# A change to a kernel

A Trainium2 kernel in raw Bass. Each change is traced through the code before it is run; then its result is given, and at the end why.

## The inputs

From the reference program:

~~~python
kernel_name = 'mk_xattn_ffn_d2_seqx_r4_72fc23'
~~~

The reference program's inputs, by name, type and shape:

~~~text
x: float32 [4, 512, 256]
ctx_1024: float32 [4, 512, 256]
L0_xattn_Wq: float32 [256, 256]
L0_xattn_bq: float32 [256]
L0_xattn_Wk: float32 [256, 256]
L0_xattn_bk: float32 [256]
L0_xattn_Wv: float32 [256, 256]
L0_xattn_bv: float32 [256]
L0_xattn_Wo: float32 [256, 256]
L0_xattn_bo: float32 [256]
L0_ffn_W_up: float32 [1024, 256]
L0_ffn_W_down: float32 [256, 1024]
L0_ffn_W_q: float32 [512, 256]
L0_ffn_keys: float32 [4, 64, 2, 64]
L0_ffn_down_embed: float32 [1024, 256]
L0_ffn_up_embed: float32 [1024, 256]
L1_xattn_Wq: float32 [256, 256]
L1_xattn_Wk: float32 [256, 256]
L1_xattn_Wv: float32 [256, 256]
L1_ffn_ln_gamma: float32 [256]
L1_ffn_ln_beta: float32 [256]
L1_ffn_gate_w: float32 [8, 256]
L1_ffn_w1: float32 [8, 512, 256]
L1_ffn_w2: float32 [8, 256, 512]
~~~

## The kernel

This version passes the check below. Parts that the changes do not touch are left out, as marked.

~~~python
from collections import namedtuple
from contextlib import ExitStack
import numpy as np
import concourse.bass as bass
from concourse import mybir
ALU = mybir.AluOpType
ACT = mybir.ActivationFunctionType
AX = mybir.AxisListType.X
F32 = mybir.dt.float32
F32R = mybir.dt.float32r
F16 = mybir.dt.float16
U32 = mybir.dt.uint32
P = 128
B, T, D = 4, 512, 256
TT, KC = T // P, D // P
H, DH = 16, 16
HG = 4
NG = H // HG
NU = NG * TT
NPAIR = H // 2
SCALE = DH ** -0.5
BIAS, UNITS = 0.1, 10
HALF = 64
BROW = 3 * DH
NB = 2 * TT
MROW = BROW + NB
# ... lines 27 to 32 stand in the diff
NE = 1024
EC = NE // P
RH, NK, RD = 4, 64, 64
# ... lines 36 to 38 left out
NTL = B * TT
FRONT, YBANK = 6, 7
RING, KEEP = 3, (3, 3, 2, 3)
# ... lines 42 to 50 left out
TAB = {"expert": (0, ME), "upto": (ME, (ME - 1) * ME), "tile": (ME + (ME - 1) * ME, NTILE)}
# ... lines 52 to 55 left out
def shape_constants():
    k = np.arange(T)
    rows = np.zeros((NB + 1, 2, T), np.float32)
# ... lines 59 to 64 left out
    rows[NB, 0] = 1
# ... lines 66 to 74 left out
    def put(name, value):
        at, n = TAB[name]
# ... lines 77 to 83 left out
    return {
# ... lines 85 to 87 left out
        "c_rows": rows,
        "c_sel": sel.reshape(2 * NK, -1),
    }
# ... lines 91 to 100 stand in the diff
        steps = {}
        def add(U, kind, b, i):
            nonlocal n
            by = "a" if kind in EMPTIED_BY_ACT else "d"
            count[by] += 1
            job = Job(n, kind, b, i, by, count[by])
# ... lines 107 to 121 stand in the diff
            scores = [("s", V // NU, 4 * (V % NU) + i) for i in range(4)] if V < LASTU else []
            for kind, b, i in scores[:2] + extra + scores[2:]:
                add(U, kind, b, i)
            if U >= 6 and U % 4 == 2 and U - 6 < LASTU:
                add(U, "ot", (U - 6) // NU, (U - 6) % NU // 4)
# ... lines 127 to 130 left out
def front_order():
    order = [("xt", 0, 0), ("xt", 1, 0), ("sim", 0, 0), ("sim", 1, 0), ("T", 0, 0)]
    for s in range(NTL + 3):
        if 0 <= s - 3 < NTL:
            order += [("at", s - 3, 0), ("at", s - 3, 1)]
        if s + 2 < NTL:
# ... lines 137 to 152 stand in the diff
        self.eng, self.sem, self.k = eng, sem, 0
    def __call__(self, ins):
        ins.then_inc(self.sem, 1)
        self.k += 1
    def wait(self):
        self.eng.wait_ge(self.sem, self.k)
def build(nc, a, out):
    ctx = ExitStack()
    with ctx:
        sb = lambda name, shape, dt=F32: ctx.enter_context(nc.sbuf_tensor(name, shape, dt))
        sem = lambda name: ctx.enter_context(nc.semaphore(name))
        rows = nc.dram_tensor("qk_rows", (2, B, 4, 3, P, T), F32, kind="Internal").ap()
# ... lines 165 to 169 left out
        wq, wk, wv = [[w_first[:, i], sb(f"w{name}1", [P, KC, D])] for i, name in enumerate("qkv")]
# ... lines 171 to 178 left out
        ident = sb("ident", [P, P])
# ... lines 180 to 185 left out
        x_tok = sb("x_tok", [P, B, TT, D])
        on = sb("on", [P, TT, D])
# ... lines 188 to 192 left out
        mv = sb("mv", [P, B, TT, 2])
        rstd = sb("rstd", [P, B, TT])
# ... lines 195 to 208 left out
        eb = lambda name, shape, dt=F32: early.enter_context(nc.sbuf_tensor(name, shape, dt))
        sq = eb("sq", [P, NPAIR, T], F32R)
        sk = eb("sk", [P, NPAIR, T], F32R)
        pt = eb("pt", [P, 8, T])
        v_aug = eb("v_aug", [P, 2, TT, H, 32])
        hl = eb("hl", [P, 4, 2, T], F32R)
        ctxT = eb("ctxT", [P, 2, KC, T])
        xnT = eb("xnT", [P, KC, T])
# ... lines 217 to 223 left out
        wdown_e = eb("wdown_e", [P, KC, NE])
        wup_e = eb("wup_e", [P, EC, D])
        wff1 = eb("wff1", [P, KC, FF])
        wff2 = eb("wff2", [P, FC, D])
        xs = eb("xs", [P, 2, KC, T], F32R)
# ... lines 229 to 236 left out
        rowz = sb("rowz", [NB + 1, T])
# ... lines 238 to 281 left out
        simcat = [xnT[:, i, :] for i in range(2)]
# ... lines 283 to 297 stand in the diff
        wst_hl = [wst[:, i].rearrange("p (w i n) -> p w i n", w=2, i=2) for i in range(2)]
# ... lines 299 to 304 left out
        st_wq = moe_w[0:RD, 0, :].rearrange("p (a d) -> p a d", d=D)
# ... lines 306 to 312 stand in the diff
        pairs = {item: n for n, item in enumerate(ring_order())}
        order4 = ring_order()
        pair_of = lambda item: ps[:, 2 + 2 * (pairs[item] % 2):4 + 2 * (pairs[item] % 2), :].rearrange("p a t -> p (a t)")
        s_x = [sem(f"x_in{b}") for b in range(B)]
        s_ctx = [sem(f"ctx_in{i}") for i in range(2)]
        s_wqk = sem("qk_weights_in"); s_w = sem("weights_in"); s_late = sem("late_weights_in"); s_ci = sem("consts_in")
# ... lines 319 to 323 left out
        s_job = sem("job_psum"); s_jd = sem("job_emptied_dve"); s_ja = sem("job_emptied_act")
        s_hi = sem("qk_high"); s_dw = sem("rows_written"); s_ld = [sem(f"stack_in{g}") for g in range(NG)]
        s_mr = [sem(f"max_rows_in{i}") for i in range(2)]
        s_st = sem("scoresT_psum"); s_e = sem("probs_ready")
        s_pv = sem("pv_psum"); s_near = sem("near_bias_applied"); s_nr = sem("near_bias_ready"); s_oT = sem("o_copied"); s_xb = sem("x_plus_bo"); s_res = sem("residual_added")
        s_v1 = sem("ln1_var"); s_d1 = sem("ln1_sd"); s_n1 = sem("ln1_out"); s_wh = sem("weights_hi"); s_wl = sem("weights_split")
        s_front = sem("front_psum"); s_fe = sem("front_emptied"); s_xsl = sem("x_split")
        s_top = sem("top8_ready"); s_small = sem("top8_exp"); s_rz = sem("top8_sum"); s_cl = sem("clamped_pairs"); s_wc = sem("clamped_weight")
# ... lines 332 to 339 stand in the diff
        s_lnv3 = sem("ln3_var"); s_lnd3 = sem("ln3_sd"); s_rs3 = sem("ln3_rstd"); s_ln3 = sem("ln3_out")
        s_gm = sem("gate_shifted"); s_ge = sem("gate_exp"); s_pick = sem("experts_picked")
        s_row = sem("sim_rows_ready"); s_rows = sem("expert_rows_known"); s_sent = [sem(f"rows_sent{i}") for i in range(2)]
        s_tile = sem("tile_tables"); s_xr = [sem(f"tile_in{i}") for i in range(3)]
        s_t1 = sem("tile_turned"); s_xh = sem("tile_hi"); s_xl = sem("tile_split")
# ... lines 345 to 355 left out
        def _(sp):
            def load_ctx(L, b):
                if L == 0 and b >= 2:
# ... lines 359 to 371 stand in the diff
            def load_stacks(L, b, g):
                if b:
                    sp.wait_ge(s_st, 2 * (LASTU * L + NU * (b - 1) + 4 * g + 3) + 2)
# ... lines 375 to 401 stand in the diff
                    for b in range(B):
# ... lines 403 to 410 stand in the diff
                            load_ctx(L, b + 2)
# ... lines 412 to 435 left out
            for b in range(1, B):
# ... lines 437 to 443 stand in the diff
            xg_rows = xg.rearrange("(p k) w -> p k w", p=P)
            for i in range(4):
# ... lines 446 to 455 stand in the diff
            for e in range(4, ME):
# ... lines 457 to 477 left out
        def _(pool):
            fills = [(eps[:], EPS), (ones[:], 1.0), (v_aug[:], 0.0), (v_aug[:, :, :, :, DH:DH + 1], 1.0),
                     (ones16[:], 1.0), (zero[:], 0.0), (gw[:, :, ME:ME + 1], 1.0 / D)]
            for i, (dst, value) in enumerate(fills):
                if i:
# ... lines 483 to 490 stand in the diff
                if L == 0:
# ... lines 492 to 543 left out
                        split_out(e)
# ... lines 545 to 550 stand in the diff
                pool.wait_ge(s_rz, n + 1)
                if n >= RING:
                    pool.wait_ge(s_wc, n - RING + 1)
                own(pool.tensor_tensor(e64[:, r], exm[:, r].unsqueeze(3).broadcast_to([P, RH, 8, 8]),
                                       ex[:, r, 1:2 * RH:2, :].unsqueeze(2).broadcast_to([P, RH, 8, 8]), ALU.mult))
# ... lines 556 to 563 left out
            pool.wait_ge(s_wl, 1)
            for s in range(NTL + 2):
                if s < NTL:
                    pool.wait_ge(s_pm, RH * s + 1)
                if s >= 2:
# ... lines 569 to 577 stand in the diff
                pool.dma_start(wexp[:, at_e + i * n:at_e + (i + 1) * n].bitcast(F32), wx[e, :, i * n:(i + 1) * n]).then_inc(s_wx[e], 16)
# ... lines 579 to 622 left out
        def _(act):
# ... lines 624 to 652 left out
            def attention(L):
                for job in table[L]["first"]:
                    empty(L, job)
                if L == 0:
                    act.activation(near[:], st_dist, ACT.Exp, scale=-BIAS).then_inc(s_nr, 1)
# ... lines 658 to 663 stand in the diff
                        if U > 5:
                            act.wait_ge(s_job, at[L, "ot", (U - 9) // NU, (U - 9) % NU // 4].n + 1)
                        act.copy(oT[:], ps[:, OBANK, :]).then_inc(s_oT, 1)
# ... lines 667 to 692 left out
            def front_copy(dst, item, func=ACT.Copy):
                act.wait_ge(s_front, front[item] + 1)
                act.activation(dst, ps[:, FRONT, :], func).then_inc(s_fe, 1)
# ... lines 696 to 709 left out
            def expand(n, h):
                act.wait_ge(s_S, RH * n + h + 1)
                if h == 0:
                    act.wait_ge(s_top, n + 1)
                if n >= KEEP[h]:
                    act.wait_ge(*((s_sum, 3 * (n - KEEP[h]) + {2: 1, 0: 2, 1: 3}[h]) if h < 3
                                  else (s_front, front["at", n - KEEP[h], 1] + 1)))
                if (n, h) == (2, 3):
                    act.wait_ge(s_wl, 2)
                act.activation(weight(n, h), pair_of(("S", n, h)), ACT.Exp, bias=negm[:, n % RING, h:h + 1]).then_inc(s_pe, 1)
            def small_exp(n):
# ... lines 721 to 729 stand in the diff
                    act.wait_ge(s_rz, n + 1)
                act.activation(weight(n, h), weight(n, h), ACT.Silu, scale=rz[:, n % RING, h:h + 1]).then_inc(s_w4, 1)
            def clamped_silu(n):
                act.wait_ge(s_cl, n + 1)
                flat = e64[:, n % RING].rearrange("p h i j -> p (h i j)")
                act.activation(flat, flat, ACT.Silu, scale=hdc[:, n % RING:n % RING + 1], accum_out=wc[:, n:n + 1]).then_inc(s_wc, 1)
# ... lines 736 to 738 left out
            def sqrt2(i, sl):
                act.wait_ge(s_v2, i + 1)
                act.activation(sd[:, sl, :], mv[:, sl, :, 1], ACT.Sqrt, bias=eps[:]).then_inc(s_d2, 1)
# ... lines 742 to 747 left out
            act.copy(ff1s[0], wff1[:]).then_inc(s_wh, 1)
            sim_copy(0)
            sqrt1(1, slice(3 * TT, NTL))
# ... lines 751 to 788 stand in the diff
                if j >= 2:
                    act.wait_ge(s_up, j - 1)
                act.copy(xhl[:, j % 2, 0, :], ps[:, j % 2, 0:D]).then_inc(s_xh, 1)
# ... lines 792 to 818 left out
        def _(pe):
            def bank_free(job):
                if job.n >= 3:
                    last = inorder[job.n - 3]
                    pe.wait_ge({"a": s_ja, "d": s_jd}[last.by], last.done)
            def extra(L, job, part):
# ... lines 825 to 892 left out
            def values(L, U):
                b, u = divmod(U, NU)
                g, c = divmod(u, TT)
                Ug = LASTU * L + U
                if L == 0:
# ... lines 898 to 904 stand in the diff
                for j in range(HG):
                    ins = pe.matmul(ps[32 * j:32 * j + 32, OBANK, :], v_aug[:, b % 2, c, HG * g + j, :],
# ... lines 907 to 936 left out
            def attention(L):
                if L == 0:
                    pe.wait_ge(s_wqk, 16 * 5)
                    pe.wait_ge(s_ci, 16 * NCI)
# ... lines 941 to 947 stand in the diff
                if L == 0:
# ... lines 949 to 954 stand in the diff
                    keys = 0 <= U < LASTU
# ... lines 956 to 981 left out
            def front_free(item):
                n = front[item]
                if n:
                    pe.wait_ge(s_fe, n)
                    kind, m, _ = order6[n - 1]
                    if kind == "xt":
# ... lines 988 to 993 stand in the diff
                    kind, m, h = order4[i - 2]
                    pe.wait_ge(*((s_fs, m + 1) if kind == "ff" else (s_pm, RH * m + h + 1)))
# ... lines 996 to 1016 left out
            def hidden(n):
                pe.wait_ge(s_wl, 1)
                pe.wait_ge(s_xsl, n // 2 + 1)
                if n:
                    pe.wait_ge(s_u, RH * n)
                tok = slice((n % 2) * P, (n % 2 + 1) * P)
                for j in range(2):
                    for k in range(KC):
                        ins = products(ps[:, j, :], lambda i: xst[n // 2 % 4][:, i, k, tok], lambda i: downs[i][:, k, 512 * j:512 * (j + 1)],
                                       k == 0, k == KC - 1)
                ins.then_inc(s_hd, 1)
            def logits(n, h):
                dst = pair_free(("S", n, h))
                if h == 0:
                    pe.wait_ge(s_tl, n + 1)
                for j in range(2):
                    for i in range(2):
                        ins = pe.matmul(dst[:, j, :], turned[n % 2][:, i, h * P:(h + 1) * P], sel[:, NX * YK * j:NX * YK * (j + 1)], start=(i == 0), stop=(i == 1))
                ins.then_inc(s_S, 1)
            def turn_weights(n, i):
                front_free(("at", n, i))
                pe.wait_ge(s_sum, 3 * n + 3)
                for c in range(4):
                    ins = pe.transpose(ps[:, FRONT, c * P:(c + 1) * P], weight(n, 3)[:, (4 * i + c) * P:(4 * i + c + 1) * P], ident[:])
                ins.then_inc(s_front, 1)
            def add_experts(n, cs):
                for c in cs:
                    if c % 4 == 0:
                        pe.wait_ge(s_fe, front["at", n, c // 4] + 1)
                    ins = pe.matmul(ps[:, YBANK, (n % 2) * D:(n % 2 + 1) * D], accT[:, c * P:(c + 1) * P], wup_e[:, c, :],
                                    start=False, stop=True, skip_group_check=True)
                    if c == EC - 1:
                        ins.then_inc(s_yu, 1)
            def ff_up(g):
                dst = pair_free(("ff", g, 0))
                pe.wait_ge(s_wl, 2)
                for r in range(4):
                    f = 4 * (g % 2) + r
                    for k in range(KC):
                        ins = products(dst[:, r // 2, 2 * P * (r % 2):2 * P * (r % 2 + 1)], lambda i: ff1s[i][:, k, f * P:(f + 1) * P],
                                       lambda j: xst[g // 2 % 4][:, j, k, :], k == 0, k == KC - 1)
                ins.then_inc(s_f, 1)
            def ff_down(g, i):
                if i == 0:
                    pe.wait_ge(s_fs, g + 1)
                if g % 2 == 0 and i == 0 and g:
                    pe.wait_ge(s_x2, g // 2)
# ... lines 1064 to 1070 stand in the diff
            attention(0)
            pe.wait_ge(s_jd, at[0, "wo", B - 1, 1].done)
            pe.wait_ge(s_late, 16 * 8)
            pe.wait_ge(s_sel, 1)
            turn_norm(0)
            turn_norm(1)
# ... lines 1077 to 1114 stand in the diff
                if j >= 2:
                    pe.wait_ge(s_xl, j - 1)
                for k in range(KC):
                    ins = pe.transpose(ps[:, j % 2, k * P:(k + 1) * P], xr[:, j % 3, k * P:(k + 1) * P], ident[:])
# ... lines 1119 to 1159 left out
        def _(dve):
# ... lines 1161 to 1168 left out
            def empty(L, job):
# ... lines 1170 to 1172 left out
                if job.kind == "s":
                    v, r = divmod(i, 4)
                    n = NG * (B * L + b) + v // 4
                    col = 8 * (r % 2) + 4 * (v // 2 % 2) + 2 * (v % 2) + r // 2
                    dve.tensor_reduce(negmax[:, n % 2, col:col + 1], src, AX, ALU.max, negate=True).then_inc(s_jd, 1)
# ... lines 1178 to 1184 stand in the diff
                    n = NG * (B * L + b) + i
                    if n >= 2:
                        dve.wait_ge(s_mr[n % 2], 32 * (n // 2))
                    dve.tensor_copy(m_sb[:, n % 2, :], src[0:HG * TT, 0:P]).then_inc(s_jd, 1)
# ... lines 1189 to 1202 left out
                if job.kind == "wo":
# ... lines 1204 to 1206 left out
                    dve.tensor_tensor(dst, src, dst, ALU.add).then_inc(s_jd, 1)
            def attention(L):
                for job in table[L]["first"]:
                    if job.by == "d":
                        empty(L, job)
# ... lines 1212 to 1217 stand in the diff
                    if L == 0 and U >= 26 and U % NU == 10 and U < 26 + 3 * NU:
                        b = (U - 26) // NU
                        dve.wait_ge(s_jd, at[0, "wo", b, 1].done)
                        ins = stats(TT * b, x_tok[:, b], mv1[:, TT * b:TT * (b + 1)])
# ... lines 1222 to 1227 left out
                    if L == 1 and U >= 21 and U % NU == 5 and U < 21 + LASTU:
# ... lines 1229 to 1231 left out
                        if b == B - 1:
                            dve.wait_ge(s_rs3, B)
                            dve.wait_ge(s_sent[b % 2], 16 * 2 * TT)
# ... lines 1235 to 1242 stand in the diff
            def ln3_variance(b):
                dve.wait_ge(s_res, NG * (b + 1))
                if b:
                    dve.wait_ge(s_ln3, TT * b)
                own_wait(stats(0, x_tok[:, b], mv3))
# ... lines 1248 to 1349 left out
            stats(0, x_tok[:, 0], mv[:, 0]).then_inc(s_lnv, 1)
            dve.wait_ge(s_wqk, 16 * 5)
# ... lines 1352 to 1358 stand in the diff
            attention(0)
            def norm1(p):
                if p:
                    dve.wait_ge(s_front, front["xt", p - 1, 0] + 1)
# ... lines 1363 to 1369 left out
            def turned_low(n):
                dve.wait_ge(s_fe, front["T", n, 0] + 1)
                dve.tensor_tensor(turned[n % 2][:, 1], ps[:, FRONT, :], turned[n % 2][:, 0].bitcast(F32), ALU.subtract).then_inc(s_tl, 1)
# ... lines 1373 to 1403 left out
            def mask(n, h):
                dve.wait_ge(s_pe, RH * n + h + 1)
                w = weight(n, h)
                dve.scalar_tensor_tensor(out=w, in0=pair_of(("S", n, h)), scalar=thr[:, n % RING, h:h + 1], in1=w, op0=ALU.is_ge, op1=ALU.mult).then_inc(s_pm, 1)
            def times_hidden(n, h):
                w = weight(n, h)
                if h == 0:
                    dve.wait_ge(s_hd, n + 1)
                    own(dve.tensor_copy(hdc[:, n % RING:n % RING + 1], ps[:, 1, 511:512]))
                dve.wait_ge(s_pm, RH * n + h + 1)
                dve.tensor_tensor(w, ps[:, 0:2, :].rearrange("p a t -> p (a t)"), w, ALU.mult).then_inc(s_u, 1)
            def norms8(n):
                r = n % RING
                dve.wait_ge(s_small, n + 1)
                own(dve.tensor_reduce(zz[:], ex[:, r, 2 * RH:3 * RH, :], AX, ALU.add))
                own(dve.tensor_tensor(exm[:, r], ex[:, r, 0:2 * RH:2, :], ixg[:, r], ALU.mult))
                own.wait()
                own(dve.reciprocal(rz[:, r], zz[:]))
                own.wait()
                own(dve.tensor_tensor(exm[:, r], exm[:, r], rz[:, r].unsqueeze(2).broadcast_to([P, RH, 8]), ALU.mult))
                own.wait()
                dve.sem_inc(s_rz, 1)
            def add_pair(p):
# ... lines 1427 to 1432 left out
                for i in range(2):
                    own(dve.scalar_tensor_tensor(out=x_tok[:, b, t + i, :], in0=last_up[:], scalar=wc[:, 2 * p + i:2 * p + i + 1], in1=x_tok[:, b, t + i, :],
                                                 op0=ALU.mult, op1=ALU.add))
                own.wait()
                for i in range(2):
                    own(dve.bn_stats(st6[:, 2 * p + i, :], x_tok[:, b, t + i, :]))
# ... lines 1439 to 1445 stand in the diff
                dve.wait_ge(s_d2, i + 1)
                dve.reciprocal(rstd[:, sl, :], sd[:, sl, :]).then_inc(s_r2, 1)
# ... lines 1448 to 1450 left out
            dve.wait_ge(s_jd, at[0, "wo", B - 1, 1].done)
            norm1(0)
            x_low(0)
            norm1(1)
# ... lines 1455 to 1491 stand in the diff
                dve.wait_ge(s_xh, j + 1)
                dve.tensor_tensor(xhl[:, j % 2, 1, :], ps[:, j % 2, 0:D], xhl[:, j % 2, 0, :].bitcast(F32), ALU.subtract).then_inc(s_xl, 1)
            def gelu_low(j):
                dve.wait_ge(s_gh, j + 1)
                dve.tensor_tensor(ghl[:, j % 2, 1, :], ps[:, 4 + j % 2, :], ghl[:, j % 2, 0, :].bitcast(F32), ALU.subtract).then_inc(s_gl, 1)
# ... lines 1497 to 1517 left out
def layout(i):
# ... lines 1519 to 1522 left out
    order = np.array([(2 * e + s) * DH + ch for s in range(2) for ch in range(DH) for e in range(NPAIR)])
# ... lines 1524 to 1544 left out
~~~

## The check

Each version is built for the chip and then run in the instruction-level simulator with its race detector on. The run must end, and the outputs must be finite and agree with the reference within bounds. A version can fail by a data race, a semaphore race, a deadlock, NaN or inf, wrong values, a read of memory that it has not written, or a refusal by the build. The simulator fills memory that was never written with NaN and refuses most reads of bytes that still belong to an earlier tile. The race detector takes semaphore waits and drains, with what follows from them, as order. Queue order serves between TensorE's matmuls and transposes, except in the row-tile case below; on another engine it does not order a compute instruction's write after an earlier compute instruction's read, whatever the distance. It also counts as data races, when nothing orders them, two engines on one PSUM bank and 32-partition quadrant, reads included; two matmuls from different row tiles of one tiling mode into one bank and quadrant; and two Pool instructions in which different Q7 cores both read or both write the same 16 partitions, the cores being counted from each operand's start partition. A wait on an engine's compute instruction covers its earlier compute instructions. Most reads of SBUF or PSUM bytes last written under another tensor's name are refused, padding included.

## Change 1, to the kernel above

~~~diff
--- before.py
+++ after.py
@@ -27,6 +27,7 @@
 LEAD = 7
 LASTU = B * NU
 JBANK = (0, 1, 7)
+EARLY = (0, 1, 3)
 OBANK = 6
 FF = 1024
 FC = FF // P
@@ -91,10 +92,12 @@
 Job = namedtuple("Job", "n kind b i by done")
 EMPTIED_BY_ACT = ("xt", "v", "on", "gt")
 PREPARE = {-22: ("xt", 0), -21: ("xt", 1), -20: ("k", 0), -17: ("k", 1), -16: ("q", 0), -15: ("q", 1), -13: ("v", 0), -12: ("v", 1)}
+PREPARE_SECOND = {-20: ("k", 0), -18: ("k", 1), -17: ("xt", 0), -16: ("xt", 1), -15: ("q", 0), -14: ("q", 1), -13: ("v", 0), -12: ("v", 1)}
 FINISH = {21: ("on", 0), 22: ("on", 1), 23: ("wo", 0), 24: ("wo", 1)}
 ROUTE = {25: ("gt", 0), 26: ("gt", 1), 27: ("gl", 0), 29: ("rk", 0)}
 FIRST = (("k", 0), ("k", 1), ("xt", 0), ("xt", 1), ("q", 0), ("q", 1), ("v", 0), ("v", 1))
 STEPS = (range(-LEAD, LASTU + 9), range(-LEAD, LASTU + 16))
+prepared = lambda L, b: PREPARE_SECOND if L and b == 1 else PREPARE
 def attention_jobs():
     n, count, table, at = 0, {"a": 0, "d": 0}, [], {}
     for L in range(2):
@@ -107,15 +110,17 @@
             at[L, kind, b, i] = job
             steps.setdefault(U, []).append(job)
             n += 1
-        for kind, i in FIRST:
+        steps["first"] = []
+        for kind, i in FIRST if L == 0 else ():
             add("first", kind, 0, i)
         for U in STEPS[L]:
             steps.setdefault(U, [])
             V = U + LEAD
             extra = []
             for b in range(B):
-                if b and U - NU * b in PREPARE:
-                    extra.append((PREPARE[U - NU * b][0], b, PREPARE[U - NU * b][1]))
+                prepare = prepared(L, b)
+                if b and U - NU * b in prepare:
+                    extra.append((prepare[U - NU * b][0], b, prepare[U - NU * b][1]))
                 late = (FINISH, ROUTE)[L]
                 if U - NU * b in late:
                     extra.append((late[U - NU * b][0], b, late[U - NU * b][1]))
@@ -137,16 +142,20 @@
             order.append(("sim", s + 2, 0))
         if s % 2 and (s + 3) // 2 < NTL // 2:
             order.append(("xt", (s + 3) // 2, 0))
+        if s in (13, 14):
+            order.append(("k", 0, s - 13))
+        if s == 15:
+            order += [("v", 0, 0), ("v", 0, 1), ("cx", 0, 0), ("cx", 0, 1), ("q", 0, 0), ("q", 0, 1)]
         if s + 1 < NTL:
             order.append(("T", s + 1, 0))
     return order
 def ring_order():
     order = []
-    for s in range(NTL + 2):
+    for s in range(NTL + 1):
         if s < NTL:
             order += [("S", s, h) for h in range(RH)]
-        if s >= 2:
-            order.append(("ff", s - 2, 0))
+        if s:
+            order.append(("ff", s - 1, 0))
     return order
 class Own:
     def __init__(self, eng, sem):
@@ -283,15 +292,15 @@
         xnb = oT[:].rearrange("p (i d) -> p i d", i=2)
         turned = [hl[:, i] for i in range(2)]
         xst = [buf.rearrange("p (i k t) -> p i k t", i=2, k=KC) for buf in
-               [xs[:, i].rearrange("p k t -> p (k t)") for i in range(2)] + [hl[:, 2 + i].rearrange("p i t -> p (i t)") for i in range(2)]]
+               [hl[:, 2 + i].rearrange("p i t -> p (i t)") for i in range(2)] + [xs[:, i].rearrange("p k t -> p (k t)") for i in range(2)]]
         wide = ([pt[:, 2 * i:2 * i + 2, :].rearrange("p a t -> p (a t)") for i in range(4)]
                 + [moe_w[:, i // 2, (i % 2) * NE:(i % 2 + 1) * NE] for i in range(4)]
                 + [w_first[:, 2 * i:2 * i + 2].rearrange("p a k d -> p (a k d)") for i in range(2)] + [wff1[:, 0]])
         weight = lambda n, h: wide[sum(KEEP[:h]) + n % KEEP[h]]
-        s64 = wdown_e[:, 1, 0:512].rearrange("p (r h i j) -> p r h i j", r=2, h=RH, i=8)
-        e64 = wdown_e[:, 0, 0:768].rearrange("p (r h i j) -> p r h i j", r=RING, h=RH, i=8)
+        s64 = wdown_e[:, 0, 512:1024].rearrange("p (r h i j) -> p r h i j", r=2, h=RH, i=8)
+        e64 = wdown_e[:, 1, 0:768].rearrange("p (r h i j) -> p r h i j", r=RING, h=RH, i=8)
         accT = xn[:].rearrange("p t d -> p (t d)")
-        ffh = on[:].rearrange("p t d -> p (t d)")
+        ffh = [on[:].rearrange("p t d -> p (t d)"), wff1[:, 1]]
         half_of = lambda buf, i: buf[:, 4 * i:4 * i + 4, :].rearrange("p a t -> p (a t)")
         ff1s = [half_of(sq, i).rearrange("p (k n) -> p k n", k=KC) for i in range(2)]
         downs = [half_of(sk, i).rearrange("p (k n) -> p k n", k=KC) for i in range(2)]
@@ -306,7 +315,8 @@
         st_keys = moe_w[0:RD, 1, 0:RH * 2 * NK]
         ps = ctx.enter_context(nc.psum_tensor("ps", [P, 8, 512], F32))
         table, at, jobs, emptied = attention_jobs()
-        jbank = lambda job: JBANK[job.n % 3]
+        early_n = range(at[1, "s", 0, 0].n, at[1, "s", 0, 4 * LEAD].n)
+        jbank = lambda job: (EARLY if job.n in early_n else JBANK)[job.n % 3]
         inorder = {job.n: job for job in at.values()}
         front = {item: n for n, item in enumerate(front_order())}
         order6 = front_order()
@@ -332,8 +342,8 @@
         s_tl = sem("sim_lo")
         s_S = sem("logit_psum"); s_pe = sem("p_exp"); s_pm = sem("p_masked")
         s_hd = sem("hd_psum"); s_u = sem("u_ready"); s_w4 = sem("expert_weights"); s_sum = sem("heads_added"); s_pown = sem("pool_own")
-        s_f = sem("ff_psum"); s_fs = sem("ff_silu"); s_fd = sem("ff_down"); s_yu = sem("y_up"); s_x2 = sem("x2_ready")
-        s_v2 = sem("ln2_var"); s_d2 = sem("ln2_sd"); s_r2 = sem("ln2_rstd")
+        s_f = sem("ff_psum"); s_fs = sem("ff_silu"); s_pre = sem("first_rows_low"); s_fd = sem("ff_down"); s_yu = sem("y_up"); s_x2 = sem("x2_ready")
+        s_cn = sem("first_norm_out"); s_v2 = sem("ln2_var"); s_d2 = sem("ln2_sd"); s_r2 = sem("ln2_rstd")
         s_zero = sem("expert_rows_zeroed"); s_tab = sem("tables_in"); s_zr = sem("zero_rows_ready")
         s_raw = [sem(f"raw_weights_in{i}") for i in range(2)]
         s_wsp = sem("expert_weights_split"); s_wxo = [sem(f"expert_weights_out{i}") for i in range(2)]; s_wx = [sem(f"expert_in{e}") for e in range(ME)]
@@ -359,13 +369,18 @@
                     sp.wait_ge(s_job, at[0, "v", b - 2, 1].n + 1)
                 if L == 1 and b < 2:
                     sp.wait_ge(s_job, at[0, "v", b + 2, 1].n + 1)
-                if L == 1 and b >= 2:
-                    sp.wait_ge(s_job, at[1, "v", b - 2, 1].n + 1)
+                if L == 1 and b == 2:
+                    sp.wait_ge(s_front, front["v", 0, 1] + 1)
+                if L == 1 and b == 3:
+                    sp.wait_ge(s_job, at[1, "v", 1, 1].n + 1)
                 sp.dma_start(ctxT[:, b % 2], kcut(a["ctx"][b])).then_inc(s_ctx[b % 2], 16)
             def write_rows(L, b, kind, s):
                 j = 2 * (kind == "k") + s
+                if L and b == 0:
+                    sp.wait_ge(s_pre, {"k": 1, "q": 3}[kind] + s)
+                else:
+                    sp.wait_ge(s_jd, at[L, kind, b, s].done)
                 dst = rows[L, b, j].rearrange("l p t -> p l t")
-                sp.wait_ge(s_jd, at[L, kind, b, s].done)
                 alone, both = (0, slice(1, 3)) if kind == "k" else (2, slice(0, 2))
                 sp.dma_start(dst[:, both, :], hl[:, j].bitcast(F32)).then_inc(s_dw, 16)
                 sp.dma_start(dst[:, alone, :], hl[:, j, 0].bitcast(F32)).then_inc(s_dw, 16)
@@ -375,27 +390,50 @@
                 if g == 0:
                     sp.wait_ge(s_dw, 128 * (B * L + b + 1))
                 for s in range(2):
-                    for j, dst in ((s, sq), (2 + s, sk)):
-                        src = rows[L, b, j].rearrange("l (i e) t -> (l i) e t", e=NPAIR)
-                        sp.dma_start(dst[HALF * s:HALF * s + BROW, 2 * g:2 * g + 2, :].bitcast(F32), src[:, 2 * g:2 * g + 2, :]).then_inc(s_ld[g], 16)
+                    stack(L, b, g, s, sq)
+                    stack(L, b, g, s, sk)
+            def stack(L, b, g, s, dst):
+                src = rows[L, b, s if dst is sq else 2 + s].rearrange("l (i e) t -> (l i) e t", e=NPAIR)
+                sp.dma_start(dst[HALF * s:HALF * s + BROW, 2 * g:2 * g + 2, :].bitcast(F32), src[:, 2 * g:2 * g + 2, :]).then_inc(s_ld[g], 16)
             def load_max(L, b, g):
                 n = NG * (B * L + b) + g
                 sp.wait_ge(s_jd, at[L, "m", b, g].done)
                 for s in range(2):
                     sp.dma_start(sq[HALF * s + MROW:HALF * s + MROW + 1, 2 * g:2 * g + 2, :].bitcast(F32),
                                  m_sb[8 * s:8 * s + 8, n % 2, :].bitcast(F32)).then_inc(s_mr[n % 2], 16)
-            def const_rows(L):
-                for s in range(2):
+            def const_rows(L, s, dst):
+                if dst is sk:
                     sp.dma_start(sk[HALF * s + BROW:HALF * s + MROW + 1, :, :].bitcast(F32),
                                  rowc[:, 0, :].bitcast(F32).unsqueeze(1).broadcast_to([NB + 1, NPAIR, T])).then_inc(s_rowin, 16)
+                else:
                     sp.dma_start(sq[HALF * s + BROW:HALF * s + MROW, :, :].bitcast(F32),
                                  (rowz if L else rowc[:, 1])[0:NB, :].bitcast(F32).unsqueeze(1).broadcast_to([NB, NPAIR, T])).then_inc(s_rowin, 16)
+            def first_rows():
+                for s in range(2):
+                    write_rows(1, 0, "k", s)
+                sp.wait_ge(s_dw, 128 * B + 64)
+                sp.wait_ge(s_hd, NTL)
+                for s in range(2):
+                    const_rows(1, s, sk)
+                for g in range(NG):
+                    for s in range(2):
+                        stack(1, 0, g, s, sk)
+                for s in range(2):
+                    write_rows(1, 0, "q", s)
+                sp.wait_ge(s_f, NTL)
+                sp.wait_ge(s_zr, 1)
+                for s in range(2):
+                    const_rows(1, s, sq)
+                sp.wait_ge(s_dw, 128 * (B + 1))
+                for g in range(NG):
+                    for s in range(2):
+                        stack(1, 0, g, s, sq)
             def attention(L):
-                for kind, s in (("k", 0), ("k", 1), ("q", 0), ("q", 1)):
-                    write_rows(L, 0, kind, s)
-                for g in range(NG):
-                    load_stacks(L, 0, g)
                 if L == 0:
+                    for kind, s in (("k", 0), ("k", 1), ("q", 0), ("q", 1)):
+                        write_rows(L, 0, kind, s)
+                    for g in range(NG):
+                        load_stacks(L, 0, g)
                     sp.wait_ge(s_wret_ps, KC + 1)
                     sp.dma_start(st_sel, a["c_sel"]).then_inc(s_selin, 16)
                 for U in STEPS[L]:
@@ -403,8 +441,9 @@
                         u = U - NU * b
                         if u + 2 in (0, 4, 8, 12):
                             load_max(L, b, (u + 2) // 4)
-                        if b and u - 1 in PREPARE and PREPARE[u - 1][0] in "kq":
-                            write_rows(L, b, *PREPARE[u - 1])
+                        prepare = prepared(L, b)
+                        if b and u - 1 in prepare and prepare[u - 1][0] in "kq":
+                            write_rows(L, b, *prepare[u - 1])
                         if b and u + 12 in (0, 4, 8, 12):
                             load_stacks(L, b, (u + 12) // 4)
                         if u == -11 and b + 2 < B or (b == 0 and u == -LEAD):
@@ -437,7 +476,9 @@
                 sp.dma_start(x_tok[:, b], tokens(a["x"][b])).then_inc(s_x[b], 16)
             load_ctx(0, 1)
             sp.wait_ge(s_rowc, 1)
-            const_rows(0)
+            for s in range(2):
+                const_rows(0, s, sk)
+                const_rows(0, s, sq)
             attention(0)
             load_ctx(1, 0)
             load_ctx(1, 1)
@@ -446,10 +487,7 @@
                 n = XROWS // P
                 k0, k1 = n * i // 4, n * (i + 1) // 4
                 sp.dma_start(xg_rows[:, k0:k1, :], zero[:].unsqueeze(1).broadcast_to([P, k1 - k0, XW])).then_inc(s_zero, 16)
-            sp.wait_ge(s_zr, 1)
-            sp.wait_ge(s_hd, NTL)
-            sp.wait_ge(s_f, NTL)
-            const_rows(1)
+            first_rows()
             attention(1)
             sp.wait_ge(s_st, 4 * LASTU)
             sp.wait_ge(s_pv, 2 * LASTU)
@@ -483,8 +521,11 @@
                     pool.wait_ge(s_ms, i)
                 pool.memset(dst, value).then_inc(s_ms, 1)
             def norm(L, b):
-                pool.wait_ge(*((s_rstd, min(b, 1) + 1), (s_r2, 1 + b // 3))[L])
-                pool.wait_ge(s_job, at[L, "xt", b - 1, 1].n + 1)
+                pool.wait_ge(*((s_rstd, min(b, 1) + 1), (s_r2, 2 + b // 3))[L])
+                if L and b == 1:
+                    pool.wait_ge(s_yu, NTL)
+                else:
+                    pool.wait_ge(s_job, at[L, "xt", b - 1, 1].n + 1)
                 for t in range(TT):
                     pool.tensor_scalar(xn[:, t, :], x_tok[:, b, t, :], mv[:, b, t, 0:1], rstd[:, b, t:t + 1],
                                        ALU.subtract, ALU.mult).then_inc(s_ln, 1)
@@ -545,6 +586,8 @@
             for i, (hi, lo, whole) in enumerate(((downs[0], downs[1], wdown_e), (ff1s[0], ff1s[1], wff1))):
                 pool.wait_ge(s_wh, i + 1)
                 pool.tensor_tensor(lo, whole[:], hi.bitcast(F32), ALU.subtract).then_inc(s_wl, 1)
+            pool.wait_ge(s_wl, 1)
+            pool.memset(rowz[:], 0.0).then_inc(s_zr, 1)
             own = Own(pool, s_pown)
             def clamped_pairs(n):
                 r = n % RING
@@ -569,9 +612,6 @@
                     add_heads(s - 2)
                 if s < NTL:
                     clamped_pairs(s)
-            pool.wait_ge(s_wc, NTL)
-            pool.memset(rowz[:], 0.0).then_inc(s_zr, 1)
-            pool.wait_ge(s_zr, 1)
             def load_expert(e, i):
                 n = EW // 4
                 at_e = (ME - 1 - e) * EW
@@ -658,6 +698,10 @@
                     sqrt(1, sd[:, 1:B, :], mv[:, 1:B, :, 1])
                 for U in STEPS[L]:
                     Ug = LASTU * L + U
+                    if L and U in (-5, -3):
+                        weights_copy(NTL - 2 + (U + 5) // 2)
+                    if L and U == 0:
+                        sqrt2(2, slice(3, 4))
                     if U >= 5 and U % 4 == 1 and U - 5 < LASTU:
                         n = (Ug - 5) // 4
                         act.wait_ge(s_pv, 4 * n + 4)
@@ -721,9 +765,9 @@
                 act.activation(ex[:, n % RING], ex[:, n % RING], ACT.Exp).then_inc(s_small, 1)
             def ff_silu(g):
                 act.wait_ge(s_f, g + 1)
-                if g:
-                    act.wait_ge(s_fd, g)
-                act.activation(ffh, pair_of(("ff", g, 0)), ACT.Silu).then_inc(s_fs, 1)
+                if g >= 2:
+                    act.wait_ge(s_fd, g - 1)
+                act.activation(ffh[g % 2], pair_of(("ff", g, 0)), ACT.Silu).then_inc(s_fs, 1)
             def weight_silu(n, h):
                 if h == 3:
                     act.wait_ge(s_u, RH * n + RH)
@@ -751,38 +795,62 @@
             act.activation(scratch[:], eps[:], ACT.Exp)
             sim_copy(1)
             turned_high(0)
-            for s in range(NTL + 3):
-                if s < NTL:
-                    expand(s, 0)
-                    expand(s, 1)
-                if 0 <= s - 3 < NTL:
-                    for i in range(2):
-                        if s > 3:
-                            act.wait_ge(s_yu, s - 3)
-                        front_copy(accT[:, 512 * i:512 * i + 512], ("at", s - 3, i))
-                if s < NTL:
-                    small_exp(s)
-                    expand(s, 2)
+            def weights_copy(n):
+                for i in range(2):
+                    if n:
+                        act.wait_ge(s_yu, n)
+                    front_copy(accT[:, 512 * i:512 * i + 512], ("at", n, i))
+            def row_high(kind, i):
+                front_copy(hl[:, 2 * (kind == "k") + i, 0], (kind, 0, i), ACT.Relu)
+            def first_values(i):
+                act.wait_ge(s_front, front["v", 0, i] + 1)
+                for h in range(2):
+                    ins = act.activation(v_aug[:, 0, 2 * i + h, :, 0:DH], ps[:, FRONT, h * D:(h + 1) * D].rearrange("p (h c) -> p h c", c=DH), ACT.Relu)
+                ins.then_inc(s_fe, 1)
+            def first_xt(i):
+                act.wait_ge(s_front, front["cx", 0, i] + 1)
+                act.copy(xnT[:, :, 2 * P * i:2 * P * (i + 1)], ps[:, FRONT, :].rearrange("p (k t) -> p k t", k=KC)).then_inc(s_fe, 1)
+            for s in range(NTL):
+                expand(s, 0)
+                expand(s, 1)
+                if s >= 3:
+                    weights_copy(s - 3)
+                small_exp(s)
+                expand(s, 2)
                 if s + 2 < NTL:
                     sim_copy(s + 2)
-                if s < NTL:
-                    expand(s, 3)
+                if s == 15:
+                    first_values(0)
+                expand(s, 3)
                 if s % 2 and (s + 3) // 2 < NTL // 2:
                     x_high((s + 3) // 2)
-                if 0 <= s - 1 < NTL:
+                if s in (13, 14):
+                    row_high("k", s - 13)
+                if s == 15:
+                    first_values(1)
+                    first_xt(0)
+                if s:
                     weight_silu(s - 1, 3)
                     weight_silu(s - 1, 2)
-                if 0 <= s - 2 < NTL:
-                    ff_silu(s - 2)
+                    ff_silu(s - 1)
                 if s + 1 < NTL:
                     turned_high(s + 1)
-                if 0 <= s - 1 < NTL:
+                if s == 15:
+                    first_xt(1)
+                    row_high("q", 0)
+                    row_high("q", 1)
+                if s:
                     weight_silu(s - 1, 0)
                     weight_silu(s - 1, 1)
                     clamped_silu(s - 1)
-                if s == NTL:
-                    sqrt2(0, slice(0, 3))
-            sqrt2(1, slice(3, 4))
+                if s == 9:
+                    sqrt2(0, slice(0, 1))
+            for h in (3, 2, 0, 1):
+                weight_silu(NTL - 1, h)
+            clamped_silu(NTL - 1)
+            weights_copy(NTL - 3)
+            ff_silu(NTL - 1)
+            sqrt2(1, slice(1, 3))
             attention(1)
             def tile_hi(j):
                 act.wait_ge(s_t1, j + 1)
@@ -898,7 +966,7 @@
                     pe.wait_ge(s_near, U + 1)
                 else:
                     pe.wait_ge(s_e, 2 * Ug + 2)
-                if u == 0:
+                if u == 0 and (b or L == 0):
                     pe.wait_ge(s_ja, at[L, "v", b, 1].done)
                 if c == 0 and Ug:
                     pe.wait_ge(s_oT, Ug // 4)
@@ -941,7 +1009,8 @@
                     pe.wait_ge(s_ms, 2)
                     pe.wait_ge(s_conv, 2)
                 else:
-                    pe.wait_ge(s_x2, NTL // 2)
+                    pe.wait_ge(s_u, RH * NTL)
+                    pe.wait_ge(s_pm, RH * NTL)
                 for job in table[L]["first"]:
                     for part in range(2):
                         extra(L, job, part)
@@ -949,6 +1018,12 @@
                     prologue()
                 pe.wait_ge(s_rowin, 16 * NROW * (L + 1))
                 for U in STEPS[L]:
+                    if L and U in (-5, -3):
+                        finish_tile(NTL - 2 + (U + 5) // 2)
+                    if L and U == 0:
+                        pe.wait_ge(s_x2, NTL // 2)
+                        last = inorder[max(n for n in early_n if n % 3 == 2)]
+                        pe.wait_ge({"a": s_ja, "d": s_jd}[last.by], last.done)
                     jobs = table[L][U]
                     scores = [job for job in jobs if job.kind == "s"]
                     extras = [job for job in jobs if job.kind in ("xt", "k", "q", "v", "on", "wo", "gt", "gl", "rk")]
@@ -988,6 +1063,8 @@
                         pe.wait_ge(s_xsl, m + 1)
                     if kind == "T":
                         pe.wait_ge(s_tl, m + 1)
+                    if kind in "kq":
+                        pe.wait_ge(s_pre, {"k": 1, "q": 3}[kind] + order6[n - 1][2])
             def pair_free(item):
                 i = pairs[item]
                 if i >= 2:
@@ -1064,7 +1141,7 @@
                 for r in range(2 * i, 2 * i + 2):
                     f = 4 * (g % 2) + r
                     for t in range(2):
-                        ins = pe.matmul(ps[:, YBANK, t * D:(t + 1) * D], ffh[:, 2 * P * r + P * t:2 * P * r + P * (t + 1)], wff2[:, f, :],
+                        ins = pe.matmul(ps[:, YBANK, t * D:(t + 1) * D], ffh[g % 2][:, 2 * P * r + P * t:2 * P * r + P * (t + 1)], wff2[:, f, :],
                                         start=(f == 0 and t == 0), stop=True, skip_group_check=True)
                 if i:
                     ins.then_inc(s_fd, 1)
@@ -1077,38 +1154,76 @@
             similarity(0)
             similarity(1)
             turn_sim(0)
-            for s in range(NTL + 3):
-                n, g, y = s, s - 3, s - 3
-                if n < NTL:
-                    hidden(n)
-                    logits(n, 0)
-                    logits(n, 1)
-                if 0 <= y < NTL:
+            def finish_tile(n):
+                turn_weights(n, 0)
+                ff_down(n, 0)
+                turn_weights(n, 1)
+                ff_down(n, 1)
+                add_experts(n, range(EC))
+            def first_projection(kind, i):
+                front_free((kind, 0, i))
+                w, src = (wk, ctxT[:, 0]) if kind == "k" else (wq, xnT)
+                if kind == "k" and i == 0:
+                    pe.wait_ge(s_ctx[0], 16 * 3)
+                if kind == "q" and i == 0:
+                    pe.wait_ge(s_fe, front["cx", 0, 1] + 1)
+                for k in range(KC):
+                    ins = pe.matmul(ps[:, FRONT, :], w[1][:, k, i * P:(i + 1) * P], src[:, k, :], start=(k == 0), stop=(k == KC - 1))
+                ins.then_inc(s_front, 1)
+            def first_values(i):
+                front_free(("v", 0, i))
+                for h in range(2):
+                    t = 2 * i + h
+                    for k in range(KC):
+                        ins = pe.matmul(ps[:, FRONT, h * D:(h + 1) * D], ctxT[:, 0, k, t * P:(t + 1) * P], wv[1][:, k, :], start=(k == 0), stop=(k == KC - 1))
+                ins.then_inc(s_front, 1)
+            def first_xt(i):
+                front_free(("cx", 0, i))
+                pe.wait_ge(s_cn, 2 * i + 2)
+                for k in range(KC):
+                    for t in range(2):
+                        ins = pe.transpose(ps[:, FRONT, k * 2 * P + t * P:k * 2 * P + (t + 1) * P], xnb[:, t, k * P:(k + 1) * P], ident[:])
+                ins.then_inc(s_front, 1)
+            for s in range(NTL):
+                y = s - 3
+                hidden(s)
+                logits(s, 0)
+                logits(s, 1)
+                if y >= 0:
                     turn_weights(y, 0)
-                if 0 <= g < NTL:
-                    ff_down(g, 0)
-                if 0 <= y < NTL:
+                    ff_down(y, 0)
                     turn_weights(y, 1)
-                if 0 <= g < NTL:
-                    ff_down(g, 1)
-                if 0 <= y < NTL:
+                    ff_down(y, 1)
                     add_experts(y, range(0, 3))
-                if n < NTL:
-                    logits(n, 2)
+                if s == 15:
+                    first_values(0)
+                logits(s, 2)
                 if s + 2 < NTL:
                     similarity(s + 2)
-                if 0 <= y < NTL:
+                if s == 15:
+                    first_values(1)
+                if y >= 0:
                     add_experts(y, range(3, 6))
-                if n < NTL:
-                    logits(n, 3)
+                logits(s, 3)
                 if s % 2 and (s + 3) // 2 < NTL // 2:
                     turn_norm((s + 3) // 2)
-                if 0 <= y < NTL:
+                if s in (13, 14):
+                    first_projection("k", s - 13)
+                if s == 15:
+                    first_xt(0)
+                if y >= 0:
                     add_experts(y, range(6, EC))
-                if 0 <= s - 2 < NTL:
-                    ff_up(s - 2)
+                if s == 15:
+                    first_xt(1)
+                if s:
+                    ff_up(s - 1)
                 if s + 1 < NTL:
                     turn_sim(s + 1)
+                if s == 15:
+                    first_projection("q", 0)
+                    first_projection("q", 1)
+            ff_up(NTL - 1)
+            finish_tile(NTL - 3)
             attention(1)
             def turn_tile(j):
                 pe.wait_ge(s_xr[j % 3], 16 * (j // 3 + 1))
@@ -1178,7 +1293,7 @@
                 if job.kind in ("k", "q"):
                     which = int(job.kind == "k")
                     j = 2 * which + i
-                    dve.wait_ge(s_hi, 4 * (B * L + b) + {"k": 0, "q": 2}[job.kind] + i + 1)
+                    dve.wait_ge(s_hi, 4 * (B * L + b - L) + {"k": 0, "q": 2}[job.kind] + i + 1)
                     dve.scalar_tensor_tensor(out=hl[:, j, 1], in0=src, scalar=0.0 if L else bqk[:, which, i:i + 1], in1=hl[:, j, 0].bitcast(F32),
                                              op0=ALU.max if L else ALU.add, op1=ALU.subtract).then_inc(s_jd, 1)
                 if job.kind == "m":
@@ -1212,6 +1327,10 @@
                 if L == 0:
                     prologue()
                 for U in STEPS[L]:
+                    if L and U == -2:
+                        add_pair(NTL // 2 - 1)
+                    if L and U == 1:
+                        rstd2(2, slice(3, 4))
                     for job in table[L][U]:
                         if job.by == "d":
                             empty(L, job)
@@ -1235,8 +1354,8 @@
                             for t in range(TT):
                                 dve.tensor_scalar(pay[:, b % 2, t, 0:D], x_tok[:, b, t, :], mv3[:, t, 0:1], rs3[:, 0, t:t + 1],
                                                   ALU.subtract, ALU.mult).then_inc(s_ln3l, 1)
-            def first_norm(L):
-                dve.wait_ge(*((s_rstd, 1), (s_r2, 1))[L])
+            def first_norm():
+                dve.wait_ge(s_rstd, 1)
                 for t in range(TT):
                     dve.tensor_scalar(xn[:, t, :], x_tok[:, 0, t, :], mv[:, 0, t, 0:1], rstd[:, 0, t:t + 1],
                                       ALU.subtract, ALU.mult).then_inc(s_ln0, 1)
@@ -1352,7 +1471,7 @@
             dve.tensor_scalar(wq[0][:], wq[0][:], SCALE * UNITS, None, ALU.mult).then_inc(s_conv, 1)
             dve.wait_ge(s_lnd, 1)
             dve.reciprocal(rstd[:, 0, :], sd[:, 0, :]).then_inc(s_rstd, 1)
-            first_norm(0)
+            first_norm()
             dve.tensor_scalar(bqk[:, 0, :], bqk[:, 0, :], SCALE * UNITS, None, ALU.mult).then_inc(s_conv, 1)
             dve.wait_ge(s_ci, 16 * NCI)
             dve.tensor_copy(rowc[:], st_rows).then_inc(s_rowc, 1)
@@ -1439,7 +1558,7 @@
                 own.wait()
                 for i in range(2):
                     own(dve.bn_aggr(mv[:, b, t + i, :], st6[:, 2 * p + i, :]))
-                if p in (5, 7):
+                if p in (1, 5, 7):
                     own.wait()
                     dve.sem_inc(s_v2, 1)
             def rstd2(i, sl):
@@ -1455,37 +1574,51 @@
             x_low(1)
             stats(3 * TT, x_tok[:, 3], mv1[:, 3 * TT:NTL]).then_inc(s_v1, 1)
             top8(0)
-            for s in range(NTL + 4):
-                n = s
-                if n < NTL:
-                    turned_low(n)
-                if s % 2 and 0 <= (s - 5) // 2 < NTL // 2:
+            def row_low(kind, i):
+                dve.wait_ge(s_fe, front[kind, 0, i] + 1)
+                j = 2 * (kind == "k") + i
+                dve.scalar_tensor_tensor(out=hl[:, j, 1], in0=ps[:, FRONT, :], scalar=0.0, in1=hl[:, j, 0].bitcast(F32),
+                                         op0=ALU.max, op1=ALU.subtract).then_inc(s_pre, 1)
+            def first_cx(i):
+                dve.wait_ge(s_front, front[("cx", 0, 0) if i else ("xt", NTL // 2 - 1, 0)] + 1)
+                for t in range(2 * i, 2 * i + 2):
+                    dve.tensor_scalar(xnb[:, t % 2, :], x_tok[:, 0, t, :], mv[:, 0, t, 0:1], rstd[:, 0, t:t + 1], ALU.subtract, ALU.mult).then_inc(s_cn, 1)
+            for s in range(NTL):
+                turned_low(s)
+                if s % 2 and s >= 5:
                     add_pair((s - 5) // 2)
                 if s == 1:
                     dve.wait_ge(s_d1, 2)
                     own(dve.reciprocal(rstd1[:, 3 * TT:NTL], sd1[:, 3 * TT:NTL]))
                     own.wait()
+                if s == 10:
+                    rstd2(0, slice(0, 1))
                 if s + 1 < NTL:
                     top8(s + 1)
                 if s % 2 and (s + 3) // 2 < NTL // 2:
                     norm1((s + 3) // 2)
-                if n < NTL:
-                    mask(n, 0)
-                    mask(n, 1)
-                    times_hidden(n, 0)
-                    mask(n, 2)
-                    times_hidden(n, 1)
-                    norms8(n)
-                    mask(n, 3)
-                    times_hidden(n, 2)
+                if s == 15:
+                    dve.wait_ge(s_r2, 1)
+                    first_cx(0)
+                mask(s, 0)
+                mask(s, 1)
+                times_hidden(s, 0)
+                mask(s, 2)
+                times_hidden(s, 1)
+                norms8(s)
+                mask(s, 3)
+                times_hidden(s, 2)
                 if s % 2 and (s + 3) // 2 < NTL // 2:
                     x_low((s + 3) // 2)
-                if n < NTL:
-                    times_hidden(n, 3)
-                if s == NTL + 1:
-                    rstd2(0, slice(0, 3))
-            rstd2(1, slice(3, 4))
-            first_norm(1)
+                if s in (13, 14):
+                    row_low("k", s - 13)
+                if s == 15:
+                    first_cx(1)
+                times_hidden(s, 3)
+            row_low("q", 0)
+            row_low("q", 1)
+            add_pair(NTL // 2 - 2)
+            rstd2(1, slice(1, 3))
             attention(1)
             tile_tables()
             def tile_low(j):
~~~

### Trace

1. Hunks in order.
- Constants: `EARLY = (0, 1, 3)`, `PREPARE_SECOND`, `prepared`.
- Job table: layer 1 loses its FIRST jobs, and batch 1 of layer 1 prepares in another order.
- `front_order` gains k, v, cx, q items on bank 6; `ring_order` puts ff one step earlier (banks 2-5).
- Aliases: `xst` halves swapped, `s64`/`e64` moved within `wdown_e`, `ffh` doubled with `wff1[:, 1]`.
- `jbank` uses EARLY for layer 1, U = -7..-1.
- New semaphores `s_pre`, `s_cn`.
- SP: `load_ctx` waits, `write_rows`, `stack`, `const_rows`, `first_rows`.
- Pool: `norm` waits; the `rowz` memset moves ahead and the `s_wc` wait goes.
- ACT, PE, DVE: layer-1 batch-0 preparation runs at s = 13..15; tiles 14 and 15 finish at U = -5 and -3 of attention(1); `s_v2`/`s_r2` now count three.

2. Does the front order match all engines? At s=13 the list gives at(10,0), at(10,1), sim 15, k0, T14; PE issues `turn_weights(10)`, `similarity(15)`, `first_projection("k", 0)`, `turn_sim(14)`, and ACT empties in that order. At s=15: at 12, v0, v1, cx0, cx1, q0, q1 on both. Tiles 13, 14, 15 follow. Each new item adds one `s_fe`, since `first_values` increments only on its second activation. After k or q the DVE reads bank 6 too; `pe.wait_ge(s_pre, {"k": 1, "q": 3}[kind] + order6[n - 1][2])` gives 1, 2, 3, 4, matching four `row_low` calls. DVE starts after `s_fe`, so ACT and DVE do not overlap on bank 6. Closed.

3. Is the ring parity consistent? S(15,0..3) are 74..77, ff14 is 78 (banks 2,3), ff15 is 79 (banks 4,5). PE issues `ff_up(14)` in s=15 and `ff_up(15)` after it. ff15 waits for item 77, `s_pm >= 64`. Consistent.

4. Does k overwrite live data in `hl`? `xst[0], xst[1]` are now hl[2], hl[3], holding pairs 4 and 5 last. Pair 4 ends with `ff_up(9)` at s=10; k0 is projected at s=13. Pair 5 ends with `ff_up(11)` at s=12; k1 comes at s=14. `row_high` waits `s_front`, and the Trainium skill says matmuls complete in program order, so those reads are over. q takes hl[0], hl[1], the `turned` buffers, after logits(15,3) on PE. Pairs 6 and 7 sit in `xs`. Closed.

5. Is `xnT` free when cx writes it at s=15? It holds `simcat`. `turn_sim(15)` precedes on PE, and ACT's `expand(15, 0)` waits `s_top >= 16`, covering top8 of tile 15. `xnb` is rewritten by `first_cx(0)` after `front[xt 7]+1` and by `first_cx(1)` after cx0's transposes. Its statistics come from `add_pair(1)` at s=7, `sqrt2(0)` at s=9, `rstd2(0)` at s=10; `s_r2 >= 1` is waited. The k and v inputs have `s_ctx[0] >= 48`, the third load into that half. `v_aug`'s readers get the ACT data through front waits: `front_free` of cx0 needs v1's `s_fe`. Closed.

6. Can s=15 deadlock? DVE does `first_cx(0)` before the masks, so PE's cx0 has its input. ACT empties v0, does expand 3, then v1 and cx0. DVE's `first_cx(1)` waits only for PE's cx0. PE's cx1 waits for that; then `ff_up(14)` runs and ACT's `ff_silu(14)` precedes its cx1 copy. That silu needs `s_fd >= 13`, given by ff_down(12) in the same trip. q1 waits `s_pre >= 3`, which follows `times_hidden(15, 3)`, and hidden(15) was issued first. `ff_up(15)` needs all masks. No cycle.

7. Tail: ACT runs `weights_copy(13)` then `ff_silu(15)`, which needs `s_fd >= 14`, from PE's `finish_tile(13)`. Of the ff silus that call needs 13 only, already done. DVE's `add_pair(6)` needs tiles 12 and 13. `finish_tile(14)` needs `s_x2 >= 7`: met before DVE enters attention(1). `(U + 5) // 2` gives tile 14 at -5, 15 at -3 on PE and ACT alike; DVE's `add_pair(7)` at -2 follows. `s_v2` reaches 2 at p=5 and 3 at p=7, so `sqrt2(2)` at U=0 and `rstd2(2)` at U=1 are served; Pool's `2 + b // 3` gives 2, 2, 3.

8. Do early jobs hit live banks? Banks 0,1 held hidden(15): `s_u >= 64`. Bank 3 held ff14: its reader on ACT precedes q's `row_high`; `s_pre` 3 gates SP before `const_rows(1, s, sq)`, and PE waits `s_rowin` for those rows. Bank 7 still collects tiles 14, 15; early jobs avoid it. At U=0 PE waits `s_x2 >= 8` and the emptying of the last early job with n % 3 == 2, so bank 7 becomes free and bank 3 can return to other use. The range ends at score 28, the first job of U=0, so the switch meets the wait exactly. Banks 4,5 (ff15) are covered by ff_down(15)'s `s_fs >= 16` at U=-3; bank 6 by tile 15's `s_fe` waits.

9. SBUF at the overlap: `accT` is `xn`. Pool's `norm(1, 1)` now waits `s_yu >= 16`, after the last read. Batch 1 needs xt only at U=-1, so k0 (-4) and k1 (-2) may precede. `s_hi` for layer 1, batch 1, k0 is 4*4+1 = 17, after 16 in layer 0. Reusing hl[2] then needs batch 0's row DMAs done: PE's scores need the stacks, and SP issued them after `s_dw`. `pt` holds expert weights of tile 15 until add_heads(15); turn_weights(15) waits `s_sum`, and scoresT starts at U=0. Closed.

10. sk and sq still hold `downs` and `ff1s`. sk is overwritten after `s_hd >= 16`, sq after `s_f >= 16`. Each k pair contributes 64 to `s_dw`, so 128*B+64 is exactly the k rows, with q not yet issued; the same four DMAs reach each `s_ld[g]`, 64 in all. `s_rowin` still has four.

11. `ffh[1]` writes `wff1[:, 1]` first at s=2. Pool reads `wff1` for the low part; `expand(2, 3)` waits `s_wl >= 2` earlier in that trip. Reuse at g+2 waits `s_fd >= g+1`. `s64` and `e64` stay disjoint: 512 columns in row 0, 768 in row 1.

12. Removed Pool wait `s_wc >= NTL`: `norm(1, 1)` gets it through `s_yu`, since ACT's clamped_silu(15) precedes `weights_copy(13)`. What `load_expert` overwrites, and whether left-out helpers still index layer-1 batch-0 jobs, stands in lines left out; no printed line shows a fault.

13. Forecast: no ordering gap found. The riskiest access is the early use of banks 0, 1, 3 beside the unfinished bank 7; `pe.wait_ge(s_x2, NTL // 2)` with the bank-3 wait at U=0 closes it. What remains is the unseen code of step 12.

Verdict before the run: it passes the check (chance of passing: 72 in 100).

### Result

The version passed the check. It also gave the right result on a Trainium2 chip.

## Why change 1 passed

A near version deadlocked:

~~~text
DeadlockException: Deadlock detected!
simulate(): machine quiescent with 21 timeline(s) still parked — deadlock:
  core 0 I-15581: parked on SemWait { wait: SyncWait { sync_type: semaphore, id: 131, ant_name: Some("qk_high"), wait_mode: sem_ge_imm, wait_value: Some(21), wait_reg: None }, receive_overhead_ns: 7 }
  core 0 I-1607: parked on SemWait { wait: SyncWait { sync_type: semaphore, id: 129, ant_name: Some("job_emptied_dve"), wait_mode: sem_ge_imm, wait_value: Some(376), wait_reg: None }, receive_overhead_ns: 35 }
[cut]
~~~

From that version to this one:

~~~diff
--- before.py
+++ after.py
@@ -1294,5 +1294,5 @@
                     which = int(job.kind == "k")
                     j = 2 * which + i
-                    dve.wait_ge(s_hi, 4 * (B * L + b) + {"k": 0, "q": 2}[job.kind] + i + 1)
+                    dve.wait_ge(s_hi, 4 * (B * L + b - L) + {"k": 0, "q": 2}[job.kind] + i + 1)
                     dve.scalar_tensor_tensor(out=hl[:, j, 1], in0=src, scalar=0.0 if L else bqk[:, which, i:i + 1], in1=hl[:, j, 0].bitcast(F32),
                                              op0=ALU.max if L else ALU.add, op1=ALU.subtract).then_inc(s_jd, 1)
~~~

The version holds because every count that lost its layer-1, batch-0 jobs was moved with them. The place most easily broken is `s_hi`. Layer 1 no longer adds FIRST jobs (`for kind, i in FIRST if L == 0 else ():`), and batch 0's k and q go through `row_high`, whose `front_copy` increments `s_fe`, not `s_hi`. So layer 0 leaves 16 counts (4 batches of 4), and batch 1 of layer 1 supplies 17 to 20.

With `4 * (B * L + b - L)` its first k waits for 4*(4+1-1)+0+0+1 = 17, which its own high part supplies.

The near version kept `4 * (B * L + b)`: 4*(4+1)+1 = 21. Its message shows a wait on "qk_high" with value 21, which is exactly that k job. Only the next batch could raise the semaphore to 21, and that lies behind this job; the parked wait on "job_emptied_dve" at 376 is likely a consequence, as the empties that raise it come from the stopped DVE queue.

The deciding rule comes from the code and the message: a cumulative wait must not exceed the increments that can be issued without first passing it.

The trace in hindsight. The forecast was right. Step 9 decided it: "`s_hi` for layer 1, batch 1, k0 is 4*4+1 = 17, after 16 in layer 0", the very term in which the near version differs. Step 7 says "`finish_tile(14)` needs `s_x2 >= 7`: met before DVE enters attention(1)". `ff_down` waits on `s_x2` only when `g % 2 == 0 and i == 0 and g`, with `g // 2`; 14 // 2 = 7, so the value is right, and `add_pair(NTL // 2 - 2)` does precede attention(1). That sentence therefore stands. Step 12 rested on left-out lines (`load_expert`, helpers); the simulator pass settles them for the simulator, and the chip run gave the right result.

To carry over. When jobs leave a shared sequence for another path with its own semaphore, recompute each wait value derived from the old job numbering and compare it with the increments still issued.
